# A change to a kernel

A Trainium2 kernel in Tile for eight cores. Each change is traced through the code before it is run; then its result is given, and at the end why.

## The inputs

From the reference program:

~~~python
kernel_name = 'mk_flamingo_gated_d1_seqx_r4_b1c8b3'
~~~

The reference program's inputs, by name, type and shape, before any split over the cores:

~~~text
x: bfloat16 [16, 128, 512]
ctx_512: bfloat16 [16, 128, 128]
g_xattn: bfloat16 [1]
g_ffn: bfloat16 [1]
L0_ffn_w_gate: bfloat16 [2048, 512]
L0_ffn_w_up: bfloat16 [2048, 512]
L0_ffn_w_down: bfloat16 [512, 2048]
~~~

## The kernel

This version passes the check below.

~~~python
import numpy as np
import concourse.bass as bass
import concourse.tile as tile
from concourse import mybir
from concourse.libnrt import PhysicalAddress, get_dma_mask_from_physical, logical_to_physical_core_id
F32 = mybir.dt.float32
F16 = mybir.dt.float16
BF16 = mybir.dt.bfloat16
I16 = mybir.dt.int16
ACT = mybir.ActivationFunctionType
ALU = mybir.AluOpType
AX = mybir.AxisListType
B, S, E = 16, 128, 512
I = 2048
NT = 128
EPS = 1e-5
CORES = ("core_a", "core_b", "hbm")
GROUPS_OUT = ((0, 0, 256), (0, 256, 256), (1, 0, 256), (1, 256, 256))
E_ON_DVE = (1, 0)
GROUPS = [list(range(8))]
ORDER = """
lnst.0:D crep.0:P km:P dm.7:T:0 tk.0:T:0 rstd.0:P ab.0:A wt.0:T:1 krep.0:D xn.0:D kbd.0.2:P kbd.0.1:D wTc.0:A tq.0:T:2
kbd.0.0:D kbd.0.3:P wt.2:T:3 qT.0:D ab.2:A lnst.1:D crep.1:P s.0.2:T:4:5 s.0.1:T:6:7 red.0.2.0:D rstd.1:P wTc.2:A
tk.1:T:0 s.0.3:T:1:2 red.0.2.1:D vg.0:P krep.1:A xn.1:D wt.1:T:3 ab.1:A red.0.3.0:D kbd.1.0:P tq.1:T:4 s.0.0:T:5:0
red.0.3.1:D kbd.1.2:P wTc.1:A red.0.1.1:D mxT.0.1:T:1 kbd.1.3:P pss:T:2 s1c:D red.0.0.0:D mT.0.1:A tanh:A kbd.1.1:P
qT.1:A st.0.2:T:2:3 red.0.1.0:D snds:P vg.1:P s.1.3:T:1:4 ex.0.2.1:A red.0.0.1:D st.0.3:T:6:7 ex.0.2.0:A red.1.3.0:D
mxT.0.0:T:0 s.1.2:T:5:2 mT.0.0:A red.1.3.1:D ex.0.3.0:A st.0.0:T:3:0 ex.0.3.1:A red.1.2.1:D st.0.1:T:1:4 ex.0.0.1:A
red.1.2.0:D sr:P psb:T:6 ex.0.0.0:A pv.0.2:T:7 pv.0.3:T swo:D ex.0.1.1:A pv.0.0:T:2 rc.0.1:D mxT.1.1:T:5 ex.0.1.0:A
coef:P s.1.1:T:0:3 ao.0.1:D ta.0.0:D mT.1.1:A x1.0.1:P pv.0.1:T xb.0.1:D st.1.3:T:6:7 rc.0.0:D st.1.2:T:1:4 ao.0.0:D
ex.1.3.1:A tb.0.0:D xb.0.0:D s.1.0:T:5:2 ex.1.3.0:A sndw.0.0:P x1.0.0:P red.1.1.0:D sq.0.0:A px.0.0:T:6 px.0.1:T:7
red.1.0.1:D xc.0.0:A mq.0:P xc.0.1:A pf.0.0:T:6 red.1.1.1:D sq.0.1:A pf.0.1:T ex.1.2.0:A red.1.0.0:D rk.0:P ex.1.2.1:A
am.0:D dm.1:T:0 mxT.1.0:T:7 pv.1.2:T:0 mT.1.0:D pv.1.3:T sc1.0:D st.1.0:T:3:2 ta.0.1:D ya.0:A tb.0.1:D st.1.1:T:5:1
dq.0:D ex.1.0.0:A sndw.0.1:P xq.0:D ta.2.2:D ex.1.0.1:A tx.0:T:4 ex.1.1.0:A xqT.0:D pv.1.0:T:7 ta.1.0:D ex.1.1.1:A
gg.0.0.0:T:6 tb.1.0:D rc.1.1:D sndw.1.0:P ao.1.1:D ta.1.1:D pv.1.1:T x1.1.1:P gg.0.0.1:T:2 rc.1.0:D sl.0.0.0:A
ao.1.0:D xb.1.0:D x1.1.0:P gu.0.0.0:T:3 sl.0.0.1:A tb.1.1:D xb.1.1:D sq.1.0:A tb.2.2:D px.1.0:T:4 sndw.1.1:P
px.1.1:T:1 hm.0.0.0:D gu.0.0.1:T:5 sndw.2:P mq.1:P xc.1.1:A sq.1.1:A xc.1.0:D pf.1.0:T:0 rk.1:P hm.0.0.1:D pf.1.1:T
me.0.0.1:D gg.0.1.1:T:7 me.0.0.0:P am.1:D mc.0.0.1:D gg.0.1.0:T:6 sl.0.1.1:A sc1.1:D mc.0.0.0:P dq.1:D ya.1:A
gu.0.1.0:T:2 sl.0.1.0:A xq.1:D ma.0.0.1:P tx.1:T:1 hm.0.1.0:D gu.0.1.1:T:3 xqT.1:A ma.0.0.0:P me.0.1.0:D gg.1.1.0:T:4
hm.0.1.1:D mc.0.1.0:P me.0.1.1:D gu.1.1.0:T:5 sl.1.1.0:A mc.0.1.1:D ma.0.1.0:D ma.0.1.1:P gu.1.1.1:T:7 ml.0.1.0:D
ml.0.0.0:D fw.0.1.0:T:0 hm.1.1.0:D ml.0.0.1:P fw.0.0.0:T:6 gg.1.1.1:T:2 a2.0.1.0:D a2.0.0.0:D ml.0.1.1:P fw.0.0.1:T:1
sl.1.1.1:A gg.1.0.0:T:3 a2.0.0.1:D mc.1.1.0:P m0.0:D hm.1.1.1:D fw.0.1.1:T:4 sl.1.0.0:A gg.1.0.1:T:5 m1.0:D a2.0.1.1:D
mc.1.1.1:P gu.1.0.1:T:2 sc2.0:D sl.1.0.1:A q16.0.0.0:D q16.0.1.1:A ma.1.1.0:P gu.1.0.0:T:7 hm.1.0.1:D q16.0.0.1:A
ma.1.1.1:D q16.0.1.0:A mc.1.0.1:P t2.0.0.0:T:3 hm.1.0.0:D t2.0.0.1:T:5 ev.0.0.0:A t2.0.1.0:T:6 t2.0.1.1:T:4 mc.1.0.0:D
ev.0.0.1:A dn.0.0.256.0.0:T:2 ev.0.1.0:D ev.0.1.1:A ma.1.0.0:P dn.0.256.256.0.0:T:1 ma.1.0.1:D ml.1.0.1:D
dn.0.256.256.0.1:T ml.1.1.1:P fw.1.0.1:T:0 ml.1.0.0:D ml.1.1.0:D fw.1.0.0:T:7 a2.1.0.1:D fw.1.1.0:T:3 a2.1.0.0:D
fw.1.1.1:T:5 a2.1.1.0:D dn.0.256.256.1.0:T m0.1:D dn.0.256.256.1.1:T a2.1.1.1:D dn.0.0.256.0.1:T m1.1:D co.0:D sc2.1:D
dn.0.0.256.1.0:T fin.0.256.256:D q16.1.0.0:A dn.0.0.256.1.1:T co.1:D q16.1.0.1:D snd.0.256.256:P q16.1.1.0:A
t2.1.0.0:T:6 q16.1.1.1:A t2.1.0.1:T:4 ev.1.0.0:D t2.1.1.0:T:1 fin.0.0.256:D ev.1.0.1:A dn.1.0.256.0.0:T:7
snd.0.0.256:P ev.1.1.0:A t2.1.1.1:T:0 dn.1.0.256.0.1:T ev.1.1.1:A dn.1.0.256.1.0:T dn.1.0.256.1.1:T
dn.1.256.128.0.0:T:3 fin.1.0.256:D dn.1.256.128.0.1:T dn.1.256.128.1.0:T snd.1.0.256:P dn.1.256.128.1.1:T
dn.1.384.128.0.0:T:6 fin.1.256.128:D dn.1.384.128.0.1:T dn.1.384.128.1.0:T snd.1.256.128:P dn.1.384.128.1.1:T
fin.1.384.128:D snd.1.384.128:P
"""
def input_shard_spec():
    return {
        "x": (CORES, None, None),
        "ctx_512": (CORES, None, None),
        "L0_ffn_w_gate": (CORES, None),
        "L0_ffn_w_up": (CORES, None),
        "L0_ffn_w_down": (None, CORES),
    }
def _hadamard(n):
    h = np.ones((1, 1), np.float32)
    while h.shape[0] < n:
        h = np.block([[h, h], [h, -h]])
    return h
def kernel(tc: tile.TileContext, ins: dict, outs: list) -> None:
    nc = tc.nc
    import ml_dtypes
    x, ctx = ins["x"], ins["ctx_512"]
    wg, wu, wd = ins["L0_ffn_w_gate"], ins["L0_ffn_w_up"], ins["L0_ffn_w_down"]
    out = outs[0]
    h512 = _hadamard(512).reshape(4, 128, 512).transpose(1, 0, 2)
    c_h = nc.inline_tensor(np.ascontiguousarray(h512).astype(np.float16), name="c_h512")
    ident = np.eye(128, dtype=np.float32)
    c_idh = nc.inline_tensor(ident.astype(np.float16), name="c_idh")
    p = np.arange(128)
    kmask = ((p[:, None] // 16) % 4 == np.arange(4)[None, :]).astype(np.float32)
    sel = -(p[:, None] % 64 == np.arange(16)[None, :]).astype(np.float32)
    c_idb = nc.inline_tensor(np.concatenate([ident, sel, kmask], 1).astype(ml_dtypes.bfloat16), name="c_idb")
    import contextlib
    R2048 = float(1.0 / np.sqrt(2048.0))
    R512 = float(1.0 / np.sqrt(512.0))
    with contextlib.ExitStack() as st:
        cp = st.enter_context(tc.tile_pool(name="const", bufs=1))
        wp = st.enter_context(tc.tile_pool(name="work", bufs=2))
        psp = st.enter_context(tc.tile_pool(name="psp", bufs=1, space=bass.MemoryType.PSUM))
        banks = [psp.tile([128, 512], F32, name=f"bank{k}") for k in range(8)]
        def bank(i, dt=F32):
            t = banks[i][:]
            return t if dt == F32 else t.bitcast(dt)
        xt = [cp.tile([128, 512], BF16, name=f"xt{b}") for b in range(2)]
        ct = cp.tile([128, 2, 128], BF16, name="ct")
        cb = cp.tile([128, 148], BF16, name="cb")
        idb, selt, kmask_b = cb[:, 0:128], cb[:, 128:144], cb[:, 144:148]
        idh = cp.tile([128, 128], F16, name="idh")
        ht = cp.tile([128, 4, 512], F16, name="ht")
        wraw = cp.tile([128, 3, 1024], BF16, name="wraw")
        gts = cp.tile([128, 2], BF16, name="gts")
        nc.sync.dma_start(out=xt[0][:], in_=x[0])
        nc.scalar.dma_start(out=cb[:], in_=c_idb[:])
        nc.sync.dma_start(out=ct[:], in_=ctx.rearrange("b t c -> t b c"))
        nc.scalar.dma_start(out=wraw[:, 0, :].rearrange("p (t h) -> p t h", t=2), in_=wg.rearrange("(t p) h -> p t h", p=128))
        nc.sync.dma_start(out=wraw[:, 1, :].rearrange("p (t h) -> p t h", t=2), in_=wu.rearrange("(t p) h -> p t h", p=128))
        nc.scalar.dma_start(out=wraw[:, 2, :].rearrange("p (t h) -> p t h", t=4), in_=wd.rearrange("(t p) h -> p t h", p=128))
        nc.sync.dma_start(out=xt[1][:], in_=x[1])
        nc.sync.dma_start(out=gts[:, 0:1], in_=ins["g_xattn"][:].partition_broadcast(128))
        nc.sync.dma_start(out=gts[:, 1:2], in_=ins["g_ffn"][:].partition_broadcast(128))
        nc.sync.dma_start(out=idh[:], in_=c_idh[:])
        nc.sync.dma_start(out=ht[:], in_=c_h[:])
        wz = cp.tile([128, 512], BF16, name="wz")
        nc.vector.memset(wz[:], 0.0)
        ones_col = cp.tile([128, 1], F32, name="ones_col")
        nc.vector.memset(ones_col[:], 1.0)
        mean_row = cp.tile([1, 128], F32, name="mean_row")
        nc.vector.memset(mean_row[:], 1.0 / (2048 * 512))
        mhalf = cp.tile([128, 1], F32, name="mhalf")
        nc.vector.memset(mhalf[:], -0.5)
        mxs = {}
        for b in range(2):
            for k in range(2):
                mx = mxs[b, k] = cp.tile([128, 2, 64], BF16, name=f"mx{b}{k}")
                nc.gpsimd.memset(mx[:], 0.0)
        vaug = []
        for b in range(2):
            va = cp.tile([128, 8, 17], BF16, name=f"vaug{b}")
            nc.gpsimd.memset(va[:], 1.0)
            vaug.append(va)
        Wgu = [cp.tile([128, 8, 1024], F16, name=f"Wgu{l}") for l in range(2)]
        Wd = cp.tile([128, 8, 1024], F16, name="Wd")
        mgu = [cp.tile([128, 1024], F16, name=f"mgu{l}") for l in range(2)]
        mdn = cp.tile([128, 1024], F16, name="mdn")
        ssum = cp.tile([128, 3], F32, name="ssum")
        junk = cp.tile([128, 1024], BF16, name="junk")
        s1 = cp.tile([1, 4], F32, name="s1")
        ssr = cp.tile([1, 4], F32, name="ssr")
        sall = cp.tile([1, 8, 4], F32, name="sall")
        wT = cp.tile([128, 3, 1024], BF16, name="wT")
        wi = cp.tile([128, 3, 1024], I16, name="wi")
        sw = cp.tile([128, 3], F32, name="sw")
        sinv = cp.tile([128, 3], F32, name="sinv")
        og = {k: cp.tile([128, 8, k[2]], BF16, name=f"og{k[0]}_{k[1]}") for k in GROUPS_OUT}
        nc.vector.memset(s1[:], 0.0)
        y16 = []
        for b in range(2):
            t = cp.tile([128, 512], F16, name=f"y16{b}")
            nc.gpsimd.memset(t[:, 0:1], 1536.0)
            y16.append(t)
        cc = st.enter_context(
            tc.collective(
                replica_groups=GROUPS,
                shared_outs=[sall[:], Wgu[0][:], Wgu[1][:], Wd[:], *(t[:] for t in og.values())],
                sems=7 + len(GROUPS_OUT),
            )
        )
        def gather(k, dst, src):
            inc = cc.remote_dma_broadcast_einops(dst, src, remote_sem=cc.sems[k], repeat="R p f -> S p R f")
            cc.wait_inc(cc.sems[k], inc, acquire=[dst])
        ms = contextlib.ExitStack()
        ms.enter_context(
            tc.manual_schedule(
                engines={mybir.EngineType.PE, mybir.EngineType.Activation, mybir.EngineType.DVE, mybir.EngineType.Pool}
            )
        )
        D = [dict(), dict()]
        PB = {}
        kmask_f = cp.tile([128, 4], F32, name="kmask_f")
        tg = cp.tile([128, 2], F32, name="tg")
        cdk = cp.tile([128, 1], F32, name="cdk")
        flo = cp.tile([128, 1], F32, name="flo")
        SHARE = {"h0": "Kbd", "he": "pT"}
        def wk(b, shape, dt, name):
            t = D[b].get(name)
            if t is None:
                t = D[b][name] = wp.tile(shape, dt, tag=f"{SHARE.get(name, name)}{b}", bufs=1, name=f"{name}{b}")
            return t
        def tr(out, src, identity, n):
            for j in range(n):
                nc.tensor.transpose(out[:, j * 128 : (j + 1) * 128], src[:, j * 128 : (j + 1) * 128], identity)
        def vec(e):
            return nc.gpsimd if e == "P" else nc.vector
        def copy(e, o, i):
            if e == "A":
                nc.scalar.activation(o, i, ACT.Copy)
            else:
                nc.vector.tensor_copy(o, i)
        def dm(e, bk, n):
            for _ in range(n):
                nc.tensor.matmul(bank(bk)[:, 0:512], lhsT=wz[:, 0:128], rhs=wz[:], start=True, stop=True)
        def dh(e, bk, n):
            for _ in range(n):
                nc.tensor.matmul(bank(bk)[:, 384:512], lhsT=wz[:, 0:128], rhs=wz[:, 0:128], start=True, stop=True)
        def lnst(e, bk, b):
            stt, mv = wk(b, [128, 6], F32, "stt"), wk(b, [128, 2], F32, "mv")
            nc.vector.bn_stats(stt[:], xt[b][:])
            nc.vector.bn_aggr(mv[:], stt[:])
        def rstd(e, bk, b):
            rs = wk(b, [128, 1], F32, "rs")
            nc.gpsimd.tensor_scalar(rs[:], D[b]["mv"][:, 1:2], EPS, None, ALU.add)
            nc.gpsimd.tensor_tensor(rs[:], rs[:], mhalf[:], ALU.pow)
        def xn(e, bk, b):
            nc.vector.tensor_scalar(wk(b, [128, 512], BF16, "xn")[:], xt[b][:], D[b]["mv"][:, 0:1], D[b]["rs"][:], ALU.subtract, ALU.mult)
        def crep(e, bk, b):
            t = wk(b, [128, 8, 4, 16], BF16, "crep")
            nc.gpsimd.tensor_copy(t[:], ct[:, b, :].rearrange("p (k d) -> p k d", d=16).unsqueeze(2).to_broadcast([128, 8, 4, 16]))
        def vg(e, bk, b):
            nc.gpsimd.tensor_copy(vaug[b][:, :, 0:16], ct[:, b, :].rearrange("p (k d) -> p k d", d=16))
        def km(e, bk):
            nc.gpsimd.tensor_copy(kmask_f[:], kmask_b)
        def tk(e, bk, b):
            PB["tk", b] = bk
            tr(bank(bk, BF16), D[b]["crep"][:].rearrange("p k g d -> p (k g d)"), idb, 4)
        def krep(e, bk, b):
            t = wk(b, [128, 4, 128], BF16, "krep")
            copy(e, t[:].rearrange("p j q -> p (j q)"), bank(PB["tk", b], BF16)[:, 0:512])
        def kbd(e, bk, b, g):
            kb = wk(b, [128, 4, 4, 128], BF16, "Kbd")
            if e == "P":
                nc.gpsimd.tensor_scalar(kb[:, :, g, :], D[b]["krep"][:], kmask_f[:, g : g + 1], 1.0, ALU.mult, ALU.mult)
            else:
                nc.vector.tensor_scalar(kb[:, :, g, :], D[b]["krep"][:], kmask_f[:, g : g + 1], None, ALU.mult)
        def tq(e, bk, b):
            PB["tq", b] = bk
            tr(bank(bk, BF16), D[b]["xn"], idb, 4)
        def qT(e, bk, b):
            t = wk(b, [128, 4, 128], BF16, "qT")
            copy(e, t[:].rearrange("p j q -> p (j q)"), bank(PB["tq", b], BF16)[:, 0:512])
        def s(e, bk, b, pr):
            PB["s", b, pr] = bk
            qt, kb = D[b]["qT"], D[b]["Kbd"]
            for hf in range(2):
                r = slice(64 * hf, 64 * hf + 64)
                nc.tensor.matmul(bank(bk[hf]), lhsT=qt[r, pr, :], rhs=kb[r, pr].rearrange("p g t -> p (g t)"), start=True, stop=True)
        def red(e, bk, b, pr, hf):
            sc = bank(PB["s", b, pr][hf])
            nc.vector.tensor_reduce(mxs[b, pr // 2][:, hf, 4 * pr : 4 * pr + 4], sc.rearrange("p (g t) -> p g t", g=4), axis=AX.X, op=ALU.max)
        def mxT(e, bk, b, k):
            PB["mxT", b, k] = bk
            nc.tensor.transpose(bank(bk, BF16)[:, 0:128], mxs[b, k][:].rearrange("p h c -> p (h c)"), idb)
        def mT(e, bk, b, k):
            copy(e, wk(b, [128, 2, 128], BF16, "mT")[:, k, :], bank(PB["mxT", b, k], BF16)[:, 0:128])
        def st_(e, bk, b, pr):
            PB["st", b, pr] = bk
            qt, kb, m = D[b]["qT"], D[b]["Kbd"], D[b]["mT"]
            for g in range(4):
                for hf in range(2):
                    r = slice(64 * hf, 64 * hf + 64)
                    c = 4 * pr + g
                    o = bank(bk[hf])[:, g * 128 : (g + 1) * 128]
                    nc.tensor.matmul(o, lhsT=selt[r, c : c + 1].to_broadcast([64, 128]), rhs=m[r, pr // 2, :], start=True, stop=False)
                    nc.tensor.matmul(o, lhsT=kb[r, pr, g, :], rhs=qt[r, pr, :], start=False, stop=True)
        def ex(e, bk, b, pr, hf):
            pT = wk(b, [128, 4, 2, 512], BF16, "pT")
            nc.scalar.activation(pT[:, pr, hf, :], bank(PB["st", b, pr][hf]), ACT.Exp, scale=0.25)
        def pv(e, bk, b, pr):
            if pr % 2 == 0:
                PB["pv", b, pr // 2] = bk
            po = bank(PB["pv", b, pr // 2])
            for hf in range(2):
                kv = 2 * pr + hf
                for g in range(4):
                    h = (kv * 4 + g) % 16
                    nc.tensor.matmul(po[:, h * 17 : h * 17 + 17], lhsT=D[b]["pT"][:, pr, hf, g * 128 : (g + 1) * 128], rhs=vaug[b][:, kv, :], start=True, stop=True)
        def pov(b, a):
            return bank(PB["pv", b, a])[:, 0:272].rearrange("p (h d) -> p h d", d=17)
        def rc(e, bk, b, a):
            nc.vector.reciprocal(wk(b, [128, 2, 16, 1], F32, "rc")[:, a], pov(b, a)[:, :, 16:17])
        def ao(e, bk, b, a):
            t = wk(b, [128, 2, 16, 16], F32, "ao")
            nc.vector.tensor_tensor(t[:, a], pov(b, a)[:, :, 0:16], D[b]["rc"][:, a].to_broadcast([128, 16, 16]), ALU.mult)
        def xb(e, bk, b, a):
            t, sm = wk(b, [128, 512], BF16, "x1b"), wk(b, [128, 2], F32, "sm")
            sl = slice(256 * a, 256 * a + 256)
            nc.vector.scalar_tensor_tensor(
                t[:, sl], D[b]["ao"][:, a].rearrange("p h d -> p (h d)"), tg[:, 0:1], xt[b][:, sl], ALU.mult, ALU.add, accum_out=sm[:, a : a + 1]
            )
        def x1(e, bk, b, a):
            t = wk(b, [128, 512], F32, "x1")[:, 256 * a : 256 * a + 256]
            nc.gpsimd.tensor_scalar(t, D[b]["ao"][:, a].rearrange("p h d -> p (h d)"), tg[:, 0:1], 1.0, ALU.mult, ALU.mult)
            nc.gpsimd.tensor_tensor(t, t, xt[b][:, 256 * a : 256 * a + 256], ALU.add)
        def sq(e, bk, b, a):
            t = wk(b, [128, 2], F32, "sq")
            nc.scalar.activation(junk[:, 256 * a : 256 * a + 256], D[b]["x1b"][:, 256 * a : 256 * a + 256], ACT.Square, accum_out=t[:, a : a + 1])
        def mq(e, bk, b):
            s_, t = D[b]["sm"], wk(b, [128, 2], F32, "mq")
            nc.gpsimd.tensor_scalar(t[:, 0:1], s_[:, 0:1], s_[:, 1:2], 1.0, ALU.add, ALU.mult)
            nc.gpsimd.tensor_scalar(t[:, 1:2], t[:, 0:1], t[:, 0:1], -1.0 / 512.0, ALU.mult, ALU.mult)
            nc.gpsimd.tensor_scalar(t[:, 1:2], t[:, 1:2], 512.0 * EPS, D[b]["sq"][:, 0:1], ALU.add, ALU.add)
        def rk(e, bk, b):
            v, r, f = wk(b, [128, 1], F32, "rv"), wk(b, [128, 1], F32, "rk"), wk(b, [128, 1], F32, "fl")
            nc.gpsimd.tensor_scalar(v[:], D[b]["sq"][:, 1:2], D[b]["mq"][:, 1:2], 512.0 * EPS, ALU.add, ALU.max)
            nc.gpsimd.tensor_tensor(r[:], v[:], mhalf[:], ALU.pow)
            nc.gpsimd.tensor_scalar(f[:], v[:], r[:], EPS, ALU.mult, ALU.mult)
        def px(e, bk, b, a):
            PB["px", b, a] = bk
            tr(bank(bk, BF16), D[b]["x1b"][:, 256 * a : 256 * a + 256], idb, 2)
        def xc(e, bk, b, a):
            t = wk(b, [128, 4, 128], BF16, "xcT")
            copy(e, t[:, 2 * a : 2 * a + 2].rearrange("p j q -> p (j q)"), bank(PB["px", b, a], BF16)[:, 0:256])
        def pf(e, bk, b, a):
            if a == 0:
                PB["pf", b] = bk
            for j in (2 * a, 2 * a + 1):
                nc.tensor.matmul(bank(PB["pf", b]), lhsT=D[b]["xcT"][:, j, :], rhs=ht[:, j, :], start=(j == 0), stop=(j == 3))
        def am(e, bk, b):
            nc.vector.tensor_reduce(wk(b, [128, 1], F32, "am")[:], bank(PB["pf", b])[:, 1:512], axis=AX.X, op=ALU.max, apply_absolute_value=True)
        def sc1(e, bk, b):
            a = wk(b, [128, 1], F32, "as")
            nc.vector.tensor_scalar(a[:], D[b]["am"][:], D[b]["fl"][:], 1.0 / 127.0, ALU.max, ALU.mult)
            nc.vector.reciprocal(wk(b, [128, 1], F32, "rq")[:], a[:])
        def ya(e, bk, b):
            src = bank(PB["pf", b])[:, 1:512]
            if e == "A":
                nc.scalar.activation(y16[b][:, 1:512], src, ACT.Copy, scale=D[b]["rq"][:], bias=1536.0)
            else:
                nc.vector.tensor_scalar(y16[b][:, 1:512], src, D[b]["rq"][:], 1536.0, ALU.mult, ALU.add)
        def dq(e, bk, b):
            nc.vector.tensor_scalar(wk(b, [128, 1], F32, "dq")[:], D[b]["as"][:], D[b]["rk"][:], None, ALU.mult)
        def xq(e, bk, b):
            nc.vector.tensor_scalar(wk(b, [128, 512], F16, "xq")[:], y16[b][:], -1536.0, D[b]["dq"][:], ALU.add, ALU.mult)
        def tx(e, bk, b):
            PB["tx", b] = bk
            tr(bank(bk, F16), D[b]["xq"], idh[:], 4)
        def xqT(e, bk, b):
            t = wk(b, [128, 4, 128], F16, "xqT")
            copy(e, t[:].rearrange("p j q -> p (j q)"), bank(PB["tx", b], F16)[:, 0:512])
        def gemm(b, l, a, bk, gu):
            for j in range(4):
                for k in range(4):
                    o = gu * 512 + k * 128
                    nc.tensor.matmul(
                        bank(bk)[:, j * 128 : (j + 1) * 128],
                        lhsT=Wgu[l][:, 4 * a + j, o : o + 128], rhs=D[b]["xqT"][:, k, :], start=(k == 0), stop=(k == 3),
                    )
        def gg(e, bk, b, l, a):
            PB["gg", b, l, a] = bk
            gemm(b, l, a, bk, 0)
        def gu(e, bk, b, l, a):
            PB["gu", b, l, a] = bk
            gemm(b, l, a, bk, 1)
        def sl(e, bk, b, l, a):
            t = wk(b, [128, 2, 2, 512], BF16, "sl")
            nc.scalar.activation(t[:, l, a, :], bank(PB["gg", b, l, a]), ACT.Silu, scale=sw[:, 0:1])
        def hm(e, bk, b, l, a):
            t = wk(b, [128, 2, 2, 512], BF16, "hb")
            nc.vector.tensor_tensor(t[:, l, a, :], bank(PB["gu", b, l, a]), D[b]["sl"][:, l, a, :], ALU.mult)
        def me(e, bk, b, l, a):
            v = D[b]["hb"][:, l, a].rearrange("p (c k w) -> p c k w", c=2, k=2)
            w = wk(b, [128, 2, 2, 512], BF16, "he")[:, l, a].rearrange("p (c k w) -> p c k w", c=2, k=2)
            vec(e).tensor_tensor(w[:, :, 0], v[:, :, 0], v[:, :, 1], ALU.add)
            vec(e).tensor_tensor(w[:, :, 1], v[:, :, 0], v[:, :, 1], ALU.subtract)
        def mc(e, bk, b, l, a):
            v = D[b]["he" if E_ON_DVE[b] else "hb"][:, l, a]
            w = wk(b, [128, 2, 2, 512], BF16, "h0")[:, l, a]
            vec(e).tensor_tensor(w[:, 0:256], v[:, 0:256], v[:, 256:512], ALU.add)
            vec(e).tensor_tensor(w[:, 256:512], v[:, 0:256], v[:, 256:512], ALU.subtract)
        def ma(e, bk, b, l, c):
            h0, h1 = D[b]["h0"], wk(b, [128, 2, 2, 512], BF16, "h1")
            vec(e).tensor_tensor(h1[:, l, c, :], h0[:, l, 0, :], h0[:, l, 1, :], ALU.subtract if c else ALU.add)
        def ml(e, bk, b, l, c):
            h1, h2 = D[b]["h1"], wk(b, [128, 2, 2, 512], BF16, "h2")
            vec(e).tensor_tensor(h2[:, l, c, :], h1[:, 0, c, :], h1[:, 1, c, :], ALU.subtract if l else ALU.add)
        def fw(e, bk, b, l, c):
            PB["fw", b, l, c] = bk
            for i in range(2):
                for k in range(2):
                    o = i * 256 + k * 128
                    if E_ON_DVE[b]:
                        nc.tensor.matmul(bank(bk)[:, o : o + 128], lhsT=D[b]["h2"][:, l, c, o : o + 128], rhs=ht[:, 0, 0:128], start=True, stop=True)
                        continue
                    nc.tensor.matmul(bank(bk)[:, i * 256 : (i + 1) * 256], lhsT=D[b]["h2"][:, l, c, o : o + 128], rhs=ht[:, k, 0:256], start=(k == 0), stop=(k == 1))
        def a2(e, bk, b, l, c):
            nc.vector.tensor_reduce(wk(b, [128, 4], F32, "am2")[:, 2 * l + c : 2 * l + c + 1], bank(PB["fw", b, l, c]), axis=AX.X, op=ALU.max, apply_absolute_value=True)
        def m0(e, bk, b):
            am2 = D[b]["am2"]
            nc.vector.tensor_scalar(wk(b, [128, 1], F32, "m0")[:], am2[:, 0:1], am2[:, 1:2], flo[:], ALU.max, ALU.max)
        def m1(e, bk, b):
            nc.vector.tensor_scalar(wk(b, [128, 1], F32, "m1")[:], D[b]["am2"][:, 2:3], D[b]["m0"][:], None, ALU.max)
        def sc2(e, bk, b):
            a = wk(b, [128, 1], F32, "a1")
            nc.vector.tensor_scalar(a[:], D[b]["am2"][:, 3:4], D[b]["m1"][:], 1.0 / 127.0, ALU.max, ALU.mult)
            nc.vector.reciprocal(wk(b, [128, 1], F32, "rq2")[:], a[:])
        def co(e, bk, b):
            nc.vector.tensor_scalar(wk(b, [128, 1], F32, "co")[:], D[b]["a1"][:], cdk[:], None, ALU.mult)
        def q16(e, bk, b, l, c):
            t = wk(b, [128, 2, 1024], F16, "q16")[:, l, c * 512 : (c + 1) * 512]
            src = bank(PB["fw", b, l, c])
            if e == "A":
                nc.scalar.activation(t, src, ACT.Copy, scale=D[b]["rq2"][:], bias=1536.0)
            else:
                nc.vector.tensor_scalar(t, src, D[b]["rq2"][:], 1536.0, ALU.mult, ALU.add)
        def t2(e, bk, b, l, c):
            PB["t2", b, l, c] = bk
            tr(bank(bk, F16), D[b]["q16"][:, l, c * 512 : (c + 1) * 512], idh[:], 4)
        def ev(e, bk, b, l, c):
            t = wk(b, [128, 2, 1024], F16, "q2T")[:, l, c * 512 : (c + 1) * 512]
            src = bank(PB["t2", b, l, c], F16)[:, 0:512]
            if e == "A":
                nc.scalar.activation(t, src, ACT.Copy, bias=-1536.0)
            else:
                nc.vector.tensor_scalar(t, src, -1536.0, None, ALU.add)
        def dn(e, bk, b, off, w, l, c):
            if l == 0 and c == 0:
                PB["dn", b, off] = bk
            py = bank(PB["dn", b, off])[:, 0:w]
            for r in range(4 * c, 4 * c + 4):
                o = l * 512 + off
                nc.tensor.matmul(py, lhsT=D[b]["q2T"][:, l, r * 128 : (r + 1) * 128], rhs=Wd[:, r, o : o + w], start=(l == 0 and r == 0), stop=(l == 1 and r == 7))
        def fin(e, bk, b, off, w):
            t = wk(b, [128, w], BF16, f"ot{off}_")
            nc.vector.scalar_tensor_tensor(t[:], bank(PB["dn", b, off])[:, 0:w], D[b]["co"][:], D[b]["x1"][:, off : off + w], ALU.mult, ALU.add)
        sends = []
        def snd(e, bk, b, off, w):
            sends.append((b, off, w))
        def ab(e, bk, m):
            nc.scalar.activation(junk[:], wraw[:, m, :], ACT.Abs, accum_out=ssum[:, m : m + 1])
        def pss(e, bk):
            PB["pss"] = bk
            nc.tensor.matmul(bank(bk)[0:1, 0:3], lhsT=ones_col[:], rhs=ssum[:], start=True, stop=True)
        def s1c(e, bk):
            nc.vector.tensor_copy(s1[:, 0:3], bank(PB["pss"])[0:1, 0:3])
        def snds(e, bk):
            gather(0, sall[:], s1[:])
        def wt(e, bk, m):
            PB["wt", m] = bk
            pt = bank(bk, BF16)
            for j in range(8):
                if m < 2:
                    ib, kh = j // 4, j % 4
                    src = wraw[:, m, ib * 512 + kh * 128 : ib * 512 + kh * 128 + 128]
                else:
                    ib, ot = j // 4, j % 4
                    src = wraw[:, m, ot * 256 + ib * 128 : ot * 256 + ib * 128 + 128]
                nc.tensor.transpose(pt[:, j * 128 : (j + 1) * 128], src, idb)
        def wTc(e, bk, m):
            copy(e, wT[:, m, :], bank(PB["wt", m], BF16)[:, 0:1024])
        def psb(e, bk):
            PB["psb"] = bk
            nc.tensor.matmul(bank(bk)[:, 0:3], lhsT=mean_row[:], rhs=ssr[:, 0:3], start=True, stop=True)
        def sr(e, bk):
            s4, s2 = (cp.tile([1, n, 4], F32, name=f"s{n}_") for n in (4, 2))
            nc.gpsimd.tensor_tensor(s4[:], sall[:, 0:4], sall[:, 4:8], ALU.add)
            nc.gpsimd.tensor_tensor(s2[:], s4[:, 0:2], s4[:, 2:4], ALU.add)
            nc.gpsimd.tensor_tensor(ssr[:], s2[:, 0], s2[:, 1], ALU.add)
        def swo(e, bk):
            nc.vector.tensor_scalar(sw[:], bank(PB["psb"])[:, 0:3], EPS, None, ALU.max)
            nc.vector.reciprocal(sinv[:], sw[:])
        def ta(e, bk, l, m):
            s_ = slice(l * 512, (l + 1) * 512) if l < 2 else slice(0, 1024)
            nc.vector.tensor_scalar(wi[:, m, s_], wT[:, m, s_], sinv[:, m : m + 1], 1.0, ALU.mult, ALU.min)
        def tb(e, bk, l, m):
            if l < 2:
                nc.vector.tensor_scalar(mgu[l][:, m * 512 : (m + 1) * 512], wi[:, m, l * 512 : (l + 1) * 512], -1.0, None, ALU.max)
            else:
                nc.vector.tensor_scalar(mdn[:], wi[:, 2, :], -1.0, None, ALU.max)
        def sndw(e, bk, l, m=None):
            if l == 2:
                gather(5, Wd[:], mdn[:])
            else:
                gather(1 + 2 * l + m, Wgu[l][:, :, m * 512 : m * 512 + 512], mgu[l][:, m * 512 : m * 512 + 512])
        def tanh(e, bk):
            nc.scalar.activation(tg[:], gts[:], ACT.Tanh)
        def coef(e, bk):
            nc.gpsimd.tensor_scalar(flo[:], sinv[:, 1:2], EPS / R2048, 1.0, ALU.mult, ALU.mult)
            nc.gpsimd.tensor_scalar(cdk[:], sw[:, 1:2], sw[:, 2:3], R2048, ALU.mult, ALU.mult)
            nc.gpsimd.tensor_tensor(cdk[:], cdk[:], tg[:, 1:2], ALU.mult)
        fns = dict(
            dm=dm, dh=dh, lnst=lnst, rstd=rstd, xn=xn, crep=crep, vg=vg, km=km, tk=tk, krep=krep, kbd=kbd, tq=tq, qT=qT, s=s, red=red,
            mxT=mxT, mT=mT, st=st_, ex=ex, pv=pv, rc=rc, ao=ao, xb=xb, x1=x1, sq=sq, mq=mq, rk=rk, px=px, xc=xc, pf=pf, am=am,
            sc1=sc1, ya=ya, dq=dq, xq=xq, tx=tx, xqT=xqT, gg=gg, gu=gu, sl=sl, hm=hm, me=me, mc=mc, ma=ma, ml=ml, fw=fw, a2=a2, m0=m0, m1=m1, sc2=sc2,
            co=co, q16=q16, t2=t2, ev=ev, dn=dn, fin=fin, snd=snd, ab=ab, pss=pss, s1c=s1c, snds=snds, wt=wt, wTc=wTc, psb=psb, sr=sr,
            swo=swo, ta=ta, tb=tb, sndw=sndw, tanh=tanh, coef=coef,
        )
        for step in ORDER.split():
            call, e, *bk = step.split(":")
            name, *args = call.split(".")
            bk = [int(v) for v in bk]
            fns[name](e, bk[0] if len(bk) == 1 else bk, *(int(v) for v in args))
        ms.close()
        def group(b, off, w):
            return next(i for i, k in enumerate(GROUPS_OUT) if k[0] == b and k[1] <= off < k[1] + k[2])
        def route(src_rank, base, node):
            src, dst = (logical_to_physical_core_id(base + r, node, trn_type="TRN2") for r in (src_rank, 0))
            return dst, get_dma_mask_from_physical(src, dst)
        last = len(GROUPS_OUT) - 1
        direct = [s_ for s_ in sends if group(*s_) != last]
        done = [GROUPS_OUT[group(*s_)] for s_ in direct]
        out_v = out.rearrange("(r b) t e -> b t r e", b=2)
        for arm in tc.SwitchCoreId([mybir.EngineType.Pool, mybir.EngineType.SP], n=512):
            rank = arm.logical % 8
            base = arm.logical - rank
            dst, mask = route(rank, base, arm.node_id_4)
            pa = PhysicalAddress.from_phys(dst, node_id=arm.node_id_4)
            for b, off, w in direct:
                i = group(b, off, w)
                k = GROUPS_OUT[i]
                cc.remote_dma(
                    og[k][:, rank, off - k[1] : off - k[1] + w], D[b][f"ot{off}_"][:], remote_sem=cc.sems[6 + i],
                    pid=pa.pnc, routing_id=pa.rid, dma_engine_mask=mask, local_sem=cc.sems[7 + last],
                )
            cc.wait_inc(cc.sems[7 + last], len(direct) * bin(mask).count("1"), acquire_for_writing=[D[b][f"ot{off}_"][:] for b, off, w in direct])
            if rank == 0:
                lines = sum(bin(route(r, base, arm.node_id_4)[1]).count("1") for r in range(8))
                for k in done:
                    i = GROUPS_OUT.index(k)
                    cc.wait_inc(cc.sems[6 + i], lines * sum(group(*s_) == i for s_ in direct), acquire=[og[k][:]])
                    nc.sync.dma_start(out=out_v[k[0]][:, :, k[1] : k[1] + k[2]], in_=og[k][:])
        k = GROUPS_OUT[last]
        inc = 0
        for b, off, w in sends:
            if group(b, off, w) == last:
                inc += cc.remote_dma_broadcast_einops(
                    og[k][:, :, off - k[1] : off - k[1] + w], D[b][f"ot{off}_"][:], remote_sem=cc.sems[6 + last], repeat="R p f -> S p R f"
                )
        cc.wait_inc(cc.sems[6 + last], inc, acquire=[og[k][:]])
        nc.sync.dma_start(out=out_v[k[0]][:, :, k[1] : k[1] + k[2]], in_=og[k][:])
~~~

## The check

Each version is built for the chip and then run in the instruction-level simulator with its race detector on. The run must end, and the outputs must be finite and agree with the reference within bounds. A version can fail by a data race, a semaphore race, a deadlock, NaN or inf, wrong values, a read of memory that it has not written, or a refusal by the build. The simulator fills memory that was never written with NaN and refuses most reads of bytes that still belong to an earlier tile. Tile gives a tile its slot at its first write; tiles of one tag take their slots in the order in which the code first writes them, while other ready work may be reordered; a deadlock over slots is found when the kernel is built.

## Change 1, to the kernel above

~~~diff
--- before.py
+++ after.py
@@ -19,37 +19,38 @@
 E_ON_DVE = (1, 0)
 GROUPS = [list(range(8))]
 ORDER = """
-lnst.0:D crep.0:P km:P dm.7:T:0 tk.0:T:0 rstd.0:P ab.0:A wt.0:T:1 krep.0:D xn.0:D kbd.0.2:P kbd.0.1:D wTc.0:A tq.0:T:2
-kbd.0.0:D kbd.0.3:P wt.2:T:3 qT.0:D ab.2:A lnst.1:D crep.1:P s.0.2:T:4:5 s.0.1:T:6:7 red.0.2.0:D rstd.1:P wTc.2:A
-tk.1:T:0 s.0.3:T:1:2 red.0.2.1:D vg.0:P krep.1:A xn.1:D wt.1:T:3 ab.1:A red.0.3.0:D kbd.1.0:P tq.1:T:4 s.0.0:T:5:0
-red.0.3.1:D kbd.1.2:P wTc.1:A red.0.1.1:D mxT.0.1:T:1 kbd.1.3:P pss:T:2 s1c:D red.0.0.0:D mT.0.1:A tanh:A kbd.1.1:P
-qT.1:A st.0.2:T:2:3 red.0.1.0:D snds:P vg.1:P s.1.3:T:1:4 ex.0.2.1:A red.0.0.1:D st.0.3:T:6:7 ex.0.2.0:A red.1.3.0:D
-mxT.0.0:T:0 s.1.2:T:5:2 mT.0.0:A red.1.3.1:D ex.0.3.0:A st.0.0:T:3:0 ex.0.3.1:A red.1.2.1:D st.0.1:T:1:4 ex.0.0.1:A
-red.1.2.0:D sr:P psb:T:6 ex.0.0.0:A pv.0.2:T:7 pv.0.3:T swo:D ex.0.1.1:A pv.0.0:T:2 rc.0.1:D mxT.1.1:T:5 ex.0.1.0:A
-coef:P s.1.1:T:0:3 ao.0.1:D ta.0.0:D mT.1.1:A x1.0.1:P pv.0.1:T xb.0.1:D st.1.3:T:6:7 rc.0.0:D st.1.2:T:1:4 ao.0.0:D
-ex.1.3.1:A tb.0.0:D xb.0.0:D s.1.0:T:5:2 ex.1.3.0:A sndw.0.0:P x1.0.0:P red.1.1.0:D sq.0.0:A px.0.0:T:6 px.0.1:T:7
-red.1.0.1:D xc.0.0:A mq.0:P xc.0.1:A pf.0.0:T:6 red.1.1.1:D sq.0.1:A pf.0.1:T ex.1.2.0:A red.1.0.0:D rk.0:P ex.1.2.1:A
-am.0:D dm.1:T:0 mxT.1.0:T:7 pv.1.2:T:0 mT.1.0:D pv.1.3:T sc1.0:D st.1.0:T:3:2 ta.0.1:D ya.0:A tb.0.1:D st.1.1:T:5:1
-dq.0:D ex.1.0.0:A sndw.0.1:P xq.0:D ta.2.2:D ex.1.0.1:A tx.0:T:4 ex.1.1.0:A xqT.0:D pv.1.0:T:7 ta.1.0:D ex.1.1.1:A
-gg.0.0.0:T:6 tb.1.0:D rc.1.1:D sndw.1.0:P ao.1.1:D ta.1.1:D pv.1.1:T x1.1.1:P gg.0.0.1:T:2 rc.1.0:D sl.0.0.0:A
-ao.1.0:D xb.1.0:D x1.1.0:P gu.0.0.0:T:3 sl.0.0.1:A tb.1.1:D xb.1.1:D sq.1.0:A tb.2.2:D px.1.0:T:4 sndw.1.1:P
-px.1.1:T:1 hm.0.0.0:D gu.0.0.1:T:5 sndw.2:P mq.1:P xc.1.1:A sq.1.1:A xc.1.0:D pf.1.0:T:0 rk.1:P hm.0.0.1:D pf.1.1:T
-me.0.0.1:D gg.0.1.1:T:7 me.0.0.0:P am.1:D mc.0.0.1:D gg.0.1.0:T:6 sl.0.1.1:A sc1.1:D mc.0.0.0:P dq.1:D ya.1:A
-gu.0.1.0:T:2 sl.0.1.0:A xq.1:D ma.0.0.1:P tx.1:T:1 hm.0.1.0:D gu.0.1.1:T:3 xqT.1:A ma.0.0.0:P me.0.1.0:D gg.1.1.0:T:4
-hm.0.1.1:D mc.0.1.0:P me.0.1.1:D gu.1.1.0:T:5 sl.1.1.0:A mc.0.1.1:D ma.0.1.0:D ma.0.1.1:P gu.1.1.1:T:7 ml.0.1.0:D
-ml.0.0.0:D fw.0.1.0:T:0 hm.1.1.0:D ml.0.0.1:P fw.0.0.0:T:6 gg.1.1.1:T:2 a2.0.1.0:D a2.0.0.0:D ml.0.1.1:P fw.0.0.1:T:1
-sl.1.1.1:A gg.1.0.0:T:3 a2.0.0.1:D mc.1.1.0:P m0.0:D hm.1.1.1:D fw.0.1.1:T:4 sl.1.0.0:A gg.1.0.1:T:5 m1.0:D a2.0.1.1:D
-mc.1.1.1:P gu.1.0.1:T:2 sc2.0:D sl.1.0.1:A q16.0.0.0:D q16.0.1.1:A ma.1.1.0:P gu.1.0.0:T:7 hm.1.0.1:D q16.0.0.1:A
-ma.1.1.1:D q16.0.1.0:A mc.1.0.1:P t2.0.0.0:T:3 hm.1.0.0:D t2.0.0.1:T:5 ev.0.0.0:A t2.0.1.0:T:6 t2.0.1.1:T:4 mc.1.0.0:D
-ev.0.0.1:A dn.0.0.256.0.0:T:2 ev.0.1.0:D ev.0.1.1:A ma.1.0.0:P dn.0.256.256.0.0:T:1 ma.1.0.1:D ml.1.0.1:D
-dn.0.256.256.0.1:T ml.1.1.1:P fw.1.0.1:T:0 ml.1.0.0:D ml.1.1.0:D fw.1.0.0:T:7 a2.1.0.1:D fw.1.1.0:T:3 a2.1.0.0:D
-fw.1.1.1:T:5 a2.1.1.0:D dn.0.256.256.1.0:T m0.1:D dn.0.256.256.1.1:T a2.1.1.1:D dn.0.0.256.0.1:T m1.1:D co.0:D sc2.1:D
-dn.0.0.256.1.0:T fin.0.256.256:D q16.1.0.0:A dn.0.0.256.1.1:T co.1:D q16.1.0.1:D snd.0.256.256:P q16.1.1.0:A
-t2.1.0.0:T:6 q16.1.1.1:A t2.1.0.1:T:4 ev.1.0.0:D t2.1.1.0:T:1 fin.0.0.256:D ev.1.0.1:A dn.1.0.256.0.0:T:7
-snd.0.0.256:P ev.1.1.0:A t2.1.1.1:T:0 dn.1.0.256.0.1:T ev.1.1.1:A dn.1.0.256.1.0:T dn.1.0.256.1.1:T
-dn.1.256.128.0.0:T:3 fin.1.0.256:D dn.1.256.128.0.1:T dn.1.256.128.1.0:T snd.1.0.256:P dn.1.256.128.1.1:T
-dn.1.384.128.0.0:T:6 fin.1.256.128:D dn.1.384.128.0.1:T dn.1.384.128.1.0:T snd.1.256.128:P dn.1.384.128.1.1:T
-fin.1.384.128:D snd.1.384.128:P
+lnst.0:D crep.0:P rstd.0:P dm.7:T:0 tk.0:T:0 ab.0:A wt.0:T:1 krep.0:D km:P vg.1:P xn.0:D kbd.0.1:P kbd.0.3:D wTc.0:A
+tq.0:T:2 kbd.0.0:D kbd.0.2:P wt.2:T:3 qT.0:D ab.2:A lnst.1:D vg.0:P s.0.3:T:4:5 crep.1:P s.0.0:T:6:7 red.0.3.1:D
+wTc.2:A rstd.1:P tk.1:T:0 s.0.2:T:1:2 red.0.3.0:D krep.1:A xn.1:D wt.1:T:3 tanh:A red.0.2.1:D ab.1:A kbd.1.1:P
+tq.1:T:4 s.0.1:T:5:0 red.0.2.0:D kbd.1.0:P qT.1:A red.0.0.1:D mxT.0.1:T:1 kbd.1.2:P pss:T:2 mT.0.1:A red.0.0.0:D
+wTc.1:A st.0.3:T:4:1 kbd.1.3:P s1c:D red.0.1.1:D st.0.2:T:6:7 ex.0.3.0:A snds:P red.0.1.0:D s.1.2:T:2:3 ex.0.3.1:A
+red.1.2.0:D ex.0.2.1:A mxT.0.0:T:0 s.1.3:T:5:1 mT.0.0:A red.1.2.1:D ex.0.2.0:A st.0.0:T:4:0 red.1.3.1:D pv.0.2:T:6
+pv.0.3:T ex.0.0.1:A red.1.3.0:D st.0.1:T:7:2 sr:P ex.0.0.0:A rc.0.1:D ex.0.1.1:A ao.0.1:D dm.1:T:3 psb:T:3 ex.0.1.0:A
+pv.0.0:T:1 xb.0.1:D x1.0.1:P mxT.1.1:T:5 swo:D mT.1.1:A pv.0.1:T sq.0.1:A px.0.1:T:0 ta.0.0:D st.1.3:T:4:6 rc.0.0:D
+xc.0.1:A coef:P tb.0.0:D ao.0.0:D s.1.1:T:2:7 ex.1.3.1:A ta.0.1:D s.1.0:T:5:3 x1.0.0:P xb.0.0:D ex.1.3.0:A red.1.1.0:D
+dm.1:T:0 px.0.0:T:0 sq.0.0:A st.1.2:T:1:4 sndw.0.0:P red.1.1.1:D xc.0.0:A mq.0:P pf.0.0:T:6 ex.1.2.0:A red.1.0.1:D
+pf.0.1:T ex.1.2.1:A red.1.0.0:D rk.0:P pv.1.2:T:0 am.0:D pv.1.3:T mxT.1.0:T:2 mT.1.0:D sc1.0:D dm.1:T:1 st.1.0:T:7:1
+tb.0.1:D ya.0:A rc.1.1:D sndw.0.1:P dq.0:D st.1.1:T:4:3 ao.1.1:D ex.1.0.0:A xq.0:D x1.1.1:P xb.1.1:D ex.1.0.1:A
+tx.0:T:5 sq.1.1:A xqT.0:D pv.1.0:T:2 px.1.1:T:6 ta.1.0:D ex.1.1.1:A gg.0.0.1:T:0 tb.1.0:D ex.1.1.0:A ta.1.1:D
+sndw.1.0:P tb.1.1:D ta.2.2:D pv.1.1:T sndw.1.1:P gg.0.0.0:T:1 rc.1.0:D ao.1.0:D xb.1.0:D sl.0.0.1:A x1.1.0:P
+gu.0.0.1:T:7 tb.2.2:D sq.1.0:A sl.0.0.0:A px.1.0:T:5 mq.1:P gu.0.0.0:T:3 hm.0.0.1:D xc.1.0:A xc.1.1:A me.0.0.1:D
+rk.1:P pf.1.0:T:4 hm.0.0.0:D pf.1.1:T me.0.0.0:D mc.0.0.1:P gg.0.1.0:T:2 am.1:D gg.0.1.1:T:0 sc1.1:D sl.0.1.0:A
+mc.0.0.0:P dq.1:D ya.1:A gu.0.1.0:T:1 sl.0.1.1:A xq.1:D ma.0.0.0:P tx.1:T:5 hm.0.1.0:D gu.0.1.1:T:7 xqT.1:A ma.0.0.1:P
+me.0.1.0:D gg.1.1.1:T:6 hm.0.1.1:D mc.0.1.0:P me.0.1.1:D gu.1.1.1:T:3 sl.1.1.1:A mc.0.1.1:D sndw.2:P ma.0.1.1:D
+ma.0.1.0:P gg.1.1.0:T:2 ml.0.0.1:D ml.0.1.1:D hm.1.1.1:D fw.0.0.1:T:4 ml.0.0.0:P sl.1.1.0:A fw.0.1.1:T:0 gu.1.1.0:T:1
+a2.0.1.1:D ml.0.1.0:P a2.0.0.1:D fw.0.0.0:T:5 gg.1.0.1:T:7 a2.0.0.0:D mc.1.1.1:P hm.1.1.0:D fw.0.1.0:T:6 sl.1.0.1:A
+gg.1.0.0:T:3 m0.0:D a2.0.1.0:D mc.1.1.0:P m1.0:D gu.1.0.1:T:2 sc2.0:D sl.1.0.0:A co.0:D q16.0.1.0:D ma.1.1.0:P
+q16.0.0.1:A gu.1.0.0:T:1 q16.0.0.0:A hm.1.0.1:D q16.0.1.1:A ma.1.1.1:D mc.1.0.1:P t2.0.0.0:T:7 hm.1.0.0:D t2.0.1.0:T:3
+ev.0.0.0:A t2.0.1.1:T:6 t2.0.0.1:T:4 mc.1.0.0:D ev.0.1.1:A dn.0.256.256.0.0:T:5 ma.1.0.1:D ev.0.1.0:A ma.1.0.0:P
+dn.0.0.256.0.0:T:2 ml.1.0.1:D ev.0.0.1:A ml.1.1.1:D fw.1.0.1:T:0 ml.1.0.0:D ml.1.1.0:P fw.1.1.1:T:1 a2.1.0.1:D
+fw.1.0.0:T:7 a2.1.1.1:D fw.1.1.0:T:6 a2.1.0.0:D dn.0.0.256.0.1:T a2.1.1.0:D dn.0.0.256.1.0:T m0.1:D dn.0.0.256.1.1:T
+m1.1:D sc2.1:D dn.0.256.256.0.1:T fin.0.0.256:D q16.1.0.0:A dn.0.256.256.1.0:T co.1:D q16.1.1.0:D snd.0.0.256:P
+q16.1.0.1:A dn.0.256.256.1.1:T q16.1.1.1:A t2.1.0.0:T:3 fin.0.256.256:D t2.1.1.0:T:4 t2.1.0.1:T:2 ev.1.0.0:D
+ev.1.1.0:A snd.0.256.256:P t2.1.1.1:T:7 ev.1.0.1:D dn.1.128.128.0.0:T:6 ev.1.1.1:A dn.1.0.128.0.0:T:0 dn.1.0.128.0.1:T
+dn.1.0.128.1.0:T dn.1.0.128.1.1:T dn.1.128.128.0.1:T fin.1.0.128:D dn.1.128.128.1.0:T dn.1.128.128.1.1:T snd.1.0.128:P
+dn.1.384.128.0.0:T:1 fin.1.128.128:D dn.1.384.128.0.1:T dn.1.384.128.1.0:T snd.1.128.128:P dn.1.384.128.1.1:T
+dn.1.256.128.0.0:T:5 fin.1.384.128:D dn.1.256.128.0.1:T dn.1.256.128.1.0:T snd.1.384.128:P dn.1.256.128.1.1:T
+fin.1.256.128:D snd.1.256.128:P
 """
 def input_shard_spec():
     return {
~~~

### Trace

1. The diff is one hunk, the string `ORDER`; no function, tile, `GROUPS_OUT` or semaphore count changes.
 - Attention part: kbd, red, vg, km and tanh steps change order and engine, and every `:T:` bank number is redrawn. It touches banks 0-7, Kbd, mx, pT and vaug.
 - Weights: `ta`/`tb`/`sndw` are reordered, and `sndw.2` comes later. It touches wi, mgu, mdn, Wgu, Wd and sems 1-5.
 - FFN: me/mc/ma/ml/fw/a2/q16/t2/ev are reordered. It touches the shared slots Kbd/h0 and pT/he.
 - Tail: batch 1's output was `(0,256)`, `(256,128)`, `(384,128)`. It is now `(0,128)`, `(128,128)`, `(384,128)`, `(256,128)`. It touches the tiles `ot{off}_`, the list `sends`, `og` and sems 6-10.

2. Are the attention inputs in place before their readers?
 - `kbd.0.1:P` follows `km:P`. Blocks 1, 3, 0, 2 are all written before `s.0.3`.
 - For batch 1, blocks 1, 0, 2, 3 and `qT.1` precede `s.1.2`.
 - `mxT.0.1` reads columns from pairs 2 and 3; `red.0.3.1`, `red.0.3.0`, `red.0.2.1` and `red.0.2.0` come before it.
 - `mxT.0.0` follows all four of `red.0.0.*` and `red.0.1.*`. `mxT.1.1` and `mxT.1.0` likewise follow their four.
 - `vg.0` and `vg.1` precede any pv. The inputs are in place.

3. Is a bank overwritten in program order before its reader? Early trips:
 - Bank 4: `s.0.3`, read by `red.0.3.0`, then `tq.1`, read by `qT.1`, then `st.0.3`, read by `ex.0.3.0`, then `st.0.0`.
 - Bank 0: `tk.1`, `krep.1`, `s.0.1` second half, `red.0.1.1`, `mxT.0.0`, `mT.0.0`, `st.0.0` second half, `ex.0.0.1`, `px.0.1`, `xc.0.1`, then `dm.1:T:0` and `px.0.0`.
 - Bank 2: `pss`, `s1c`, `s.1.2`, `red.1.2.0`, `st.0.1`, `ex.0.1.1`, `s.1.1`, `red.1.1.0`.
 - Bank 3: `wt.1`, `wTc.1`, `s.1.2` second half, `red.1.2.1`, `dm.1:T:3`, `psb`, `swo`, `s.1.0`.

 Every writer follows the previous reader.

4. Middle trip:
 - Bank 6 holds `pf.0` until `am.0` and `ya.0`; `px.1.1:T:6` comes after `ya.0`.
 - Bank 0 holds `pv.1.2` and `pv.1.3`, read by `rc.1.1` and `ao.1.1`, then `gg.0.0.1`.
 - Bank 2 holds `pv.1.0` and `pv.1.1`, read by `rc.1.0` and `ao.1.0`, then `gg.0.1.0`.
 - Bank 4 holds `pf.1` through `ya.1`, and `fw.0.0.1:T:4` comes later.

 Last trip:
 - `t2.1.0.1:T:2` follows `fin.0.0.256`, the reader of bank 2.
 - `dn.1.128.128.0.0:T:6` follows `q16.1.1.0`.
 - `dn.1.0.128.0.0:T:0` follows `q16.1.0.1`.
 - `dn.1.256.128.0.0:T:5` follows `fin.0.256.256`.

 Interleaved groups such as `dn.1.128` and `dn.1.0` sit in different banks, so one start flag cannot clear the other's bits (the Trainium skill's "PSUM — Partial Sum Buffer": a first matmul clears over one whole bank). No bank fault appears.

5. Do the weight steps keep their order?
 - `pss` follows `ab.0`, `ab.2` and `ab.1`. `ta.0.0` follows `swo` and `wTc.0`.
 - Each `sndw` follows its `tb`, and `sndw.2` follows `tb.2.2` and precedes the first `dn`.
 - `coef` follows `tanh` and `swo`; `m0.0`, the first reader of `flo`, comes later.

 These hold.

6. Do the FFN steps read written data?
 - `ml.0.0.1` needs `ma.0.0.1` and `ma.0.1.1`, both earlier. `ml.0.0.0` needs `ma.0.0.0` and `ma.0.1.0`, both earlier.
 - `m0.0` reads am2 columns 0 and 1, set by `a2.0.0.0` and `a2.0.0.1`. `m1.0` reads column 2, set by `a2.0.1.0` just before. `sc2.0` reads column 3, set by `a2.0.1.1`.
 - Batch 1 has `a2.1.0.1`, `a2.1.1.1`, `a2.1.0.0` and `a2.1.1.0` before `m0.1`.
 - Slots: he takes pT0 at `me.0.0.1`, after `pv.0.1`. h0 takes Kbd1 at `mc.1.1.1`, after `st.1.1`.

 No slot is asked for while program order still has a reader to come.

7. Do the new output pieces fit the sends?
 - `fin.1.0.128` and `fin.1.128.128` make `ot0_` and `ot128_` with w = 128, read from x1 columns 0-127 and 128-255.
 - `group(1,0,128)`: 0 <= 0 < 256 gives 2. `group(1,128,128)`: 0 <= 128 < 256 gives 2. Offsets 384 and 256 give 3, which is `last`.
 - The remote destination for offset 128 is `og[k][:, rank, 128:256]`, in bounds.
 - `sends` = (0,0,256), (0,256,256), (1,0,128), (1,128,128), (1,384,128), (1,256,128), and `direct` is the first four.
 - The local wait is `len(direct) * bin(mask).count("1")`, four sends times the mask's bits, which matches the four `remote_dma` calls on `sems[7+last]`.

8. Does the receive side still match? `done = [GROUPS_OUT[group(*s_)] for s_ in direct]` makes one entry per send, not per group. The base version has groups 0, 1, 2, giving three distinct entries. Now the list is (0,256,256), (0,0,256), (1,0,256), (1,0,256) up to the order of batch 0; group 2 appears twice.

9. Rank 0 runs `for k in done:` by hand, with L = `lines`.
 - The two entries for batch 0: each `sum(...)` is 1. Each waits L on sem 6 or 7, and eight senders supply L.
 - Third entry, i = 2: the sum over `direct` is 2. It waits 2L on `cc.sems[8]`. Eight ranks each send two pieces there, for a total of 2L, so this wait is met and the first store is issued.
 - Fourth entry, i = 2 again: another `cc.wait_inc(cc.sems[8], lines * 2, acquire=[og[k][:]])`.

 Who supplies that second 2L? Only `remote_sem=cc.sems[6 + i]` in the `direct` loop raises sem 8. The trailing broadcast uses `cc.sems[6 + last]`, which is 9, and the gathers use 0-5. Supply is 2L and demand is 4L.

10. Could the second wait be met by the value already reached? The method takes an increment count, as in `inc = cc.remote_dma_broadcast_einops(...)` followed by `wait_inc(..., inc)`, so it asks for that many further increments. Its body is not printed; in the passing code no semaphore has two waits on one path. On the reading its name and argument give, rank 0 stops there, and its final store on the sync queue stands behind it. Under an absolute reading, only a repeated store of the same data would remain.

11. Weighing: the schedule, banks, slots and operands check out. The one fault is the duplicated group in `done`, met on every schedule at rank 0: a wait for 2L increments that nobody sends. The forecast is a hang, either found by the builder's accounting or seen when the simulator stops. The remaining doubt is the unseen body of `wait_inc`.

Verdict before the run: it deadlocks (chance of passing: 10 in 100).

### Result

The version deadlocked.

~~~text
concourse.bass_interp.DeadlockException: Deadlock detected!
 Core 0 deadlocked waiting for Sem97 (barrier_Pool_Activation_PE_DVE_SP_release), sem=0 is_ge 1 in instruction I-9575
 Core 0 deadlocked waiting for Sem97 (barrier_Pool_Activation_PE_DVE_SP_release), sem=0 is_ge 1 in instruction I-9577
~~~

## Trying a fix

Steps 8 and 9 found it: `done` repeats (1, 0, 256), so 4L is announced on `cc.sems[8]` against 2L sent. Only rank 0 announces it, matching core 0 alone at Sem97, whose release stays 0; the link to that barrier is likely. Each group must appear once in `done`.

~~~diff
--- before.py
+++ after.py
@@ -486,5 +486,5 @@
         last = len(GROUPS_OUT) - 1
         direct = [s_ for s_ in sends if group(*s_) != last]
-        done = [GROUPS_OUT[group(*s_)] for s_ in direct]
+        done = list(dict.fromkeys(GROUPS_OUT[group(*s_)] for s_ in direct))
         out_v = out.rearrange("(r b) t e -> b t r e", b=2)
         for arm in tc.SwitchCoreId([mybir.EngineType.Pool, mybir.EngineType.SP], n=512):
~~~

`done` becomes the two batch 0 groups and (1, 0, 256), each once. The announced counts are L, L and 2L, equal to what eight ranks send, and each group is stored once. The four local completions still match `len(direct)`, and the last group still has two broadcasts. The remaining risk is a wrong value in the redrawn schedule that the deadlock hid; the bank and slot walk found none. Chance of passing: 91 in 100.

The patched version passed the check.

The run confirms that with one entry per group in `done` the kernel ends and its outputs agree; the patched version was not run on a chip. It does not show the likely link to Sem97. The patch cures the fault: it removes the surplus announcement and the repeated store of the same data, adds no order and gives up no part of the change. The printed code shows no other line to mend.

## Why change 1 failed

The deciding rule is a settled tool fact: `cc.wait_inc`, as called here, executes nothing. This core's later accesses of `og[k]` wait, and the kernel's end waits for every announced count. The first store of group 2 can go at 2L; the second needs 4L and never starts.

The line also stands in the original kernel. Its tail sent `(1,0,256)` whole, so each group in `direct` had one send. A chip would be harmed too (not run), since the 2L missing increments have no sender there either.

The trace in hindsight. The forecast was right, for the right cause. Steps 8 and 9 decided it, and the recount agrees.

Step 10 is false in "rank 0 stops there": `wait_inc` holds no engine; the second store of `og[k]` and the kernel's end wait instead.

Step 10 rested on the unprinted body of `wait_inc`. The result fits its reading of further increments; under the absolute reading the second wait would have been met. The bank, slot and FFN orders in steps 2 to 6 recount correctly, and the patched version, with the same `ORDER`, passed. Step 1 overstates in "every `:T:` bank number is redrawn": `tk.0:T:0`, `wt.0:T:1` and `tq.0:T:2`, among others, keep theirs. It also overstates in "change order and engine": among the steps that it lists, only some kbd steps change engine, and the red, vg, km and tanh steps keep theirs. No later step rests on either.

To carry over. When a schedule change splits one send into several of the same group, check every list built per send that drives waits per group, and compare the total announced on each semaphore with the increments its senders supply.
